# A change to a kernel

A Trainium2 kernel in raw Bass. Each change is traced through the code before it is run; then its result is given, and at the end why.

## The inputs

From the reference program:

~~~python
kernel_name = 'mk_adj_resnorm_d1_adj_r2_8d99d3'
~~~

The reference program's inputs, by name, type and shape:

~~~text
x: float32 [2048, 256]
adj: int32 [2048, 2048]
nodemask: int32 [2048]
L0_gnn_h_target: float32 [2048, 256]
L0_gnn_ln1_scale: float32 [256]
L0_gnn_ln1_bias: float32 [256]
L0_gnn_Wq: float32 [256, 256]
L0_gnn_bq: float32 [256]
L0_gnn_Wk: float32 [256, 256]
L0_gnn_bk: float32 [256]
L0_gnn_Wv: float32 [256, 256]
L0_gnn_bv: float32 [256]
L0_gnn_Wo: float32 [256, 256]
L0_gnn_bo: float32 [256]
L0_gnn_ln2_scale: float32 [256]
L0_gnn_ln2_bias: float32 [256]
L0_gnn_W1: float32 [256, 1024]
L0_gnn_W2: float32 [1024, 256]
~~~

## The kernel

This version passes the check below. Parts that the changes do not touch are left out, as marked.

~~~python
from contextlib import ExitStack
import concourse.bass as bass
from concourse import mybir
ALU = mybir.AluOpType
ACT = mybir.ActivationFunctionType
AX = mybir.AxisListType
F32 = mybir.dt.float32
F16 = mybir.dt.float16
BF16 = mybir.dt.bfloat16
I32 = mybir.dt.int32
U32 = mybir.dt.uint32
P = 128
EPS = 1e-5
# ... lines 14 to 16 left out
def graph_attention(nc, x, adj, nodemask, h_target, ln1_scale, ln1_bias, Wq, bq, Wk, bk, Wv, bv, Wo, bo,
                    ln2_scale, ln2_bias, W1, W2, out):
    N, D = x.shape
    H = 8
    HD = D // H
    DF = W1.shape[1]
    TILES = N // P
    DK = D // P
    FK = DF // P
    CH = 512
    CT = CH // P
    CHUNKS = N // CH
    Q_SCALE = 1.0 / float(HD) ** 0.5
    KV = 2 * D
    TAB = 2 * D
    SLOTS = [16, 8, 7, 6, 5, 5, 5, 4, 4, 4, 3, 3, 3, 2, 2, 2]
# ... lines 33 to 35 left out
    ORDER = list(range(TILES - 1, -1, -1))
    PICKS = 16
    EXT = 2 + PICKS
    COLS = sum(2 + s for s in SLOTS)
    col_of = [sum(2 + s for s in SLOTS[:i]) for i in range(TILES)]
# ... lines 41 to 52 left out
    TR = 13
    CR = 3
# ... lines 55 to 62 stand in the diff
    RING_BEGIN = 16
    KV_SLOTS = TILES
    WARM = 32
    HALF = N // 2
    HPG = 4
# ... lines 68 to 72 left out
    with ctx:
        def sb(name, shape, dt=F32):
            return ctx.enter_context(nc.sbuf_tensor(name, shape, dt))
        def sem(name):
            return ctx.enter_context(nc.semaphore(name))
# ... lines 78 to 81 left out
        ident = sb("ident", [P, P])
        minus_half = sb("minus_half", [P, 8])
# ... lines 84 to 93 left out
        node = sb("node", [P, TILES])
# ... lines 95 to 106 stand in the diff
        cand = sb("cand", [P, 2, SEGS * 8])
# ... lines 108 to 120 left out
        places = sb("places", [P, COLS], U32)
# ... lines 122 to 131 left out
        tab = sb("tab", [P, TR, TAB])
        wq_sb = sb("wq_sb", [P, DK, D])
# ... lines 134 to 155 left out
        arena = sb("arena", [P, RING * KV])
        at = 0
# ... lines 158 to 161 left out
        at = RING_BEGIN * KV
        adj_sb = [arena[:, at:at + N].bitcast(I32), w1_sb[:, :, :].rearrange("p k n -> p (k n)").bitcast(I32),
                  w2_sb[:, :, :].rearrange("p k n -> p (k n)").bitcast(I32), arena[:, at + N:at + 2 * N].bitcast(I32),
                  own_t[:, :, :, :].rearrange("p r k n -> p (r k n)").bitcast(I32),
                  gelu_t[:, :, :, :].rearrange("p r f n -> p (r f n)").bitcast(I32)]
        assert len(adj_sb) == AR
# ... lines 168 to 173 stand in the diff
        at += CELLS * P // 2
        spread = arena[:, at:at + CELLS * COLS // 2].bitcast(F16).rearrange("p (c n) -> p c n", c=CELLS)
        at += CELLS * COLS // 2
        bits = arena[:, at:at + UB * P].bitcast(I32).rearrange("p (b n) -> p b n", b=UB)
        at += UB * P
        vals = arena[:, at:at + UB * P].rearrange("p (b n) -> p b n", b=UB)
        at += UB * P
# ... lines 181 to 190 stand in the diff
        at += KV
        key_rows = tab_flat[:, at:at + N // 2].bitcast(BF16)
        at += N // 2
        assert at <= TR * TAB
        kv_ring = arena[:, :].rearrange("p (r n) -> p r n", r=RING)
        dense_logits = arena[:, 0:LR * N].rearrange("p (r n) -> p r n", r=LR)
        q_rows = arena[:, 0:2 * N].rearrange("p (t n) -> p t n", t=TILES)
# ... lines 198 to 201 left out
        at = (LR + 4) * N
# ... lines 203 to 231 left out
        bkv_loaded = sem("bkv_loaded")
# ... lines 233 to 239 stand in the diff
        rows_copied = sem("rows_copied")
        const_step = sem("const_step")
# ... lines 242 to 247 left out
        stat_step = sem("stat_step")
        var_ready = sem("var_ready")
        rstd_step = sem("rstd_step")
        rstd_ready = sem("rstd_ready")
        normed = sem("normed")
        h_turned = sem("h_turned")
# ... lines 254 to 285 left out
        def pieces_of(m):
            edge = SLOTS[ORDER[m]]
# ... lines 288 to 293 stand in the diff
        shifted = sem("shifted")
# ... lines 295 to 340 left out
        lone_waits = {eng.engine: sem(f"lone_waits_{n}") for n, eng in (("sp", nc.sync), ("dve", nc.vector), ("pool", nc.gpsimd))}
# ... lines 342 to 362 left out
        def own_of(n):
            return n if n < TILES else n + TILES
# ... lines 365 to 375 left out
        KEYS, VALUES = 0, 1
        stretches = [(KEYS, 0, a, b) for a, b in pieces_of(0)]
        for m in range(TILES):
            if m + 1 < TILES:
                stretches += [(KEYS, m + 1, a, b) for a, b in pieces_of(m + 1)]
            stretches += [(VALUES, m, a, b) for a, b in pieces_of(m)]
        def work_in(stretch):
# ... lines 383 to 394 stand in the diff
        first_use = {}
        for step, some in edge_work.items():
            for stage, m, a, _ in some:
                if stage == KEYS and a == 0:
                    first_use[m] = step
        own_work = {}
        for step in range(-LEAD, TILES + 1):
# ... lines 402 to 413 left out
        stat_groups, group_at, column_of = [], {}, {}
# ... lines 415 to 421 left out
        for lo in (0, TILES):
# ... lines 423 to 434 left out
        def edge_rows(m):
            return kv_ring[:, ring_at[m]:ring_at[m] + SLOTS[ORDER[m]], :]
        def node_of(n):
            if n >= TILES:
                return node[:, n - TILES:n - TILES + 1]
            at = col_of[ORDER[n]] + 1
            return place_value[:, at:at + 1]
# ... lines 442 to 451 stand in the diff
                sp.dma_start(adj_sb[t % AR], adj[t * P:(t + 1) * P, :]).then_inc(adj_loaded[t % AR], 16)
            def save_kv(t):
                sp.wait_ge(kv_read, t + 2)
                sp.dma_start(kv_dram[1 + t * P:1 + (t + 2) * P, :].rearrange("(i p) n -> p i n", p=P),
                             kv_out[:, t:t + 2, :]).then_inc(kv_saved, 16)
            load_x(0)
            for w, a in enumerate((ln1_scale, ln1_bias)):
                sp.dma_start(ln1_col[:, w, :], a.rearrange("(k p) -> p k", p=P),
                             allow_slow_non_contiguous=True).then_inc(ln_loaded, 16)
# ... lines 461 to 473 stand in the diff
            for dst, a in ((bqo[:, 0:D], bq), (bqo[:, D:KV], bo)):
                sp.dma_start(dst, a.rearrange("(a n) -> a n", a=1)).then_inc(bias_loaded, 16)
            for t in range(12, TILES):
# ... lines 477 to 485 stand in the diff
            wait_marked(sp, TILES - 1)
# ... lines 487 to 532 left out
        def _(pool):
            pool.memset(ident[:, :], 0.0).then_inc(const_step, 1)
            pool.wait_ge(const_step, 1)
            pool.affine_select(out=ident[:, :], in_=ident[:, :], compare_op=ALU.not_equal, fill=1.0, base=0,
                               pattern=[[-1, P]], channel_multiplier=1).then_inc(const_step, 1)
            pool.wait_ge(const_step, 2)
            pool.memset(minus_half[:, :], -0.5).then_inc(ident_ready, 1)
# ... lines 540 to 551 stand in the diff
                    if t > 0:
                        pool.wait_ge(v_added, t)
# ... lines 554 to 565 stand in the diff
            pool.wait_ge(const_ready, 1)
            rsqrt1(1)
            pool.wait_ge(rstd_ready, 2)
            pool.tensor_copy(key_rows[32:33, :], row_number[:, 1, :]).then_inc(const_ready, 1)
            pool.wait_ge(const_ready, 2)
            pool.memset(key_rows[64:65, :], float((2 ** UB - 1) * KEY)).then_inc(const_ready, 1)
            pool.wait_ge(const_ready, 3)
            pool.memset(code_weights[:, :], 0.0).then_inc(const_step, 1)
            for b in range(UB):
                pool.wait_ge(const_step, 6 + b)
                pool.affine_select(out=code_weights[:, :], in_=code_weights[:, :], compare_op=ALU.not_equal,
                                   fill=-float(KEY * 2 ** b), base=-b, pattern=[[-UB, CW]],
                                   channel_multiplier=1).then_inc(const_step, 1)
            pool.wait_ge(const_step, 6 + UB)
            pool.memset(ones_bf[:, :], 1.0).then_inc(bias_ready, 1)
# ... lines 581 to 588 stand in the diff
                               pattern=[[1, P]], channel_multiplier=-1).then_inc(const_step, 1)
            pool.iota(numbers[:, :], pattern=[[1, P]], base=0, channel_multiplier=0).then_inc(const_step, 1)
            pool.iota(classes[:, :], pattern=[[-1, NCLS]], base=CLASSES[0], channel_multiplier=0).then_inc(const_step, 1)
            pool.iota(target_number[:, :], pattern=[[CH, QUARTERS], [1, UB]], base=0,
                      channel_multiplier=UB).then_inc(const_step, 1)
            pool.memset(mean_ones[:, :], 1.0 / N).then_inc(const_step, 1)
            pool.memset(row_zero[:, :], 0.0).then_inc(const_step, 1)
            for k, places_of_class in enumerate(ROOM):
                pool.memset(room[:, k:k + 1], float(places_of_class)).then_inc(const_step, 1)
            pool.wait_ge(const_step, 13 + UB + NCLS)
# ... lines 599 to 604 left out
            pool.tensor_scalar(bqo[:, 0:D], bqo[:, 0:D], Q_SCALE, None, ALU.mult).then_inc(bias_step, 1)
# ... lines 606 to 614 left out
            def fetch(m, j):
                i = ORDER[m]
# ... lines 617 to 623 stand in the diff
                    pool.indirect_dma_start(tab[:, m % TR, :], None, tab_dram[:, :], at).then_inc(own_gathered[m % OWN_RING], 16)
                else:
# ... lines 626 to 631 left out
                        pool.wait_ge(context_ready, ring_free[m])
# ... lines 633 to 638 stand in the diff
                    pool.wait_ge(y_sum_ready, TILES)
# ... lines 640 to 643 left out
                pool.dma_start(tab[:, r, :], tab_dram[t * P:(t + 1) * P, :]).then_inc(rows_loaded[o % OWN_RING], 16)
            def rsqrt_group(key):
# ... lines 646 to 648 left out
                pool.tensor_tensor(rstd_late[:, a:b], var_late[:, a:b], minus_half[:, 0:b - a], ALU.pow).then_inc(rstd_late_ready, 1)
# ... lines 650 to 658 left out
            def finish(lo):
                hi = lo + TILES
                for s in range(lo - LEAD, hi + 1):
                    step = s - lo
                    begin = fetched_by[step - 1] if step > -LEAD else 0
                    middle = (begin + fetched_by[step]) // 2 if step > -LEAD else fetched_by[step]
                    if lo == 0:
                        for m, j in rows_to_fetch[begin:middle]:
                            fetch(m, j)
                    else:
                        for m in own_work[step]:
                            fetch_dense(own_of(lo + m))
                    if (lo, step) in group_at:
                        rsqrt_group((lo, step))
# ... lines 673 to 678 stand in the diff
                    pool.wait_ge(y_saved[r], 16 * (hi // YR))
# ... lines 680 to 693 left out
        def _(pe):
            pe.wait_ge(ident_ready, 1)
            def turn_rows(c):
                pe.wait_ge(normed, CT * (c + 1))
                for half in range(2):
                    n = 2 * c + half
                    if n >= 2:
                        pe.wait_ge(h_copied, DK * (n - 1))
# ... lines 702 to 708 stand in the diff
                    t = CT * c + i
                    pe.wait_ge(h_copied, DK * (t // 2 + 1))
                    if t >= 2:
                        pe.wait_ge(kv_read, t - 1)
                    if t == 0:
                        pe.wait_ge(wkv_loaded, 32)
                    for k in range(DK):
                        mm = pe.matmul(proj_ps[i % 2], h_t[:, c % 2, k, i * P:(i + 1) * P], wkv[:, k, :],
                                       start=(k == 0), stop=(k == DK - 1))
                    mm.then_inc(projected, 1)
            def make_keys(q):
                if q == 0:
                    pe.wait_ge(const_ready, 5)
                wait_marked(pe, QT * q + QT - 1)
                for n in range(QK):
                    if q > 0:
                        pe.wait_ge(keys_read, QK * (q - 1) + n + 1)
                    if q == QUARTERS - 1 and n == QK - 1:
                        pe.wait_ge(mean_copied, 1)
                    pe.matmul(code_ps[n], ones_bf[:, :], key_rows[:, n * CH:(n + 1) * CH], start=True, stop=False,
                              skip_group_check=True)
                    for j in range(QT):
                        mm = pe.matmul(code_ps[n][CW * j:CW * (j + 1), :], code_weights[:, :],
                                       edges[:, (QT * q + j) % ER, n * CH:(n + 1) * CH], start=False, stop=True,
                                       skip_group_check=True)
                    mm.then_inc(coded, 1)
# ... lines 735 to 739 left out
            for _ in range(WARM):
                pe.transpose(banks[7][:, 0:P], ident[:, :], ident[:, :])
            turn_rows(0)
            pe.wait_ge(node_ready, 1)
            pe.transpose(banks[7][:, 0:TILES], node_rows[:, :], ident[0:TILES, 0:TILES]).then_inc(node_turned, 1)
# ... lines 745 to 759 stand in the diff
            pe.wait_ge(classed, 1)
# ... lines 761 to 770 left out
            def turn_tally():
                pe.wait_ge(tally_ready, 1)
                pe.transpose(tally_ps[0:1, 0:P], tally_row[:, :], ident[:, :]).then_inc(tally_turned, 1)
# ... lines 774 to 841 left out
            def finish(lo):
                hi = lo + TILES
                for s in range(lo - LEAD, hi):
                    own_now = [own_of(lo + m) for m in own_work[s - lo - 1]] if s > lo - LEAD else []
# ... lines 846 to 875 left out
            with pe.Else():
# ... lines 877 to 889 left out
                def score_half(t, h, half, first):
                    rows = slice(HD * (h % HPG), HD * (h % HPG + 1))
# ... lines 892 to 895 left out
                    for n in range(HALF // CH):
                        col = half * HALF + n * CH
# ... lines 898 to 968 left out
                for t in range(TILES):
                    for k in range(DK):
                        if t * DK + k >= 2:
                            pe.wait_ge(ctxt_kept, t * DK + k - 1)
                        pe.transpose(banks[k][:, 0:P], ctx_rows[:, t, k * P:(k + 1) * P], ident[:, :]).then_inc(ctxt_back, 1)
# ... lines 974 to 977 left out
        def _(act):
# ... lines 979 to 987 stand in the diff
                for half in range(2):
                    act.wait_ge(h_turned, 2 * c + half + 1)
                    for k in range(DK):
                        act.activation(h_t[:, c % 2, k, half * 2 * P:(half + 1) * 2 * P],
                                       turn_ps[half][:, 2 * k * P:2 * (k + 1) * P], ACT.Identity,
                                       bias=ln1_col[:, 1, k:k + 1], scale=ln1_col[:, 0, k:k + 1]).then_inc(h_copied, 1)
            def find_edges(t):
                act.wait_ge(adj_loaded[t % AR], 16 * (t // AR + 1))
                edges_free(act, t)
                if t == ER - QT:
                    act.wait_ge(const_ready, 2)
                act.activation(edges[:, t % ER, :], adj_sb[t % AR], ACT.Relu, bias=1.0, scale=-STEEP,
                               accum_out=tally[:, 0, t:t + 1]).then_inc(edges_ready, 1)
            def count(t):
# ... lines 1002 to 1004 left out
                act.activation(no_use, edges[:, t % ER, :], ACT.Identity, bias=0.0, scale=1.0,
# ... lines 1006 to 1008 left out
            for dst, a in ((bkv_bc[:, 0:D], bk), (bkv_bc[:, D:KV], bv)):
                act.dma_start(dst, a.partition_broadcast(P)).then_inc(bkv_loaded, 16)
# ... lines 1011 to 1033 stand in the diff
            act.wait_ge(mean_projected, 1)
            act.copy(row_zero[:, D:KV], mean_ps[0:1, 0:D]).then_inc(mean_copied, 1)
# ... lines 1036 to 1039 left out
            def copy_context(n):
                if n >= 2:
                    act.wait_ge(attn_ready, n - 1)
                if n < TILES:
                    act.wait_ge(ctxt_turned, n + 1)
                    act.copy(ctx_t[:, n % 2, :, :].rearrange("p k n -> p (k n)"), ctxt_ps[:, 0:D]).then_inc(ctxt_copied, 1)
# ... lines 1046 to 1051 stand in the diff
                act.activation(part, part, ACT.Exp).then_inc(exp_done, 1)
# ... lines 1053 to 1058 left out
            def normalise_own(o):
                act.wait_ge(shift_late_ready, group_of["own", o] + 1)
                at = column_of["own", o]
                rows = tab[:, o % TR, 0:D]
                act.activation(rows, rows, ACT.Identity, bias=shift_late[:, at:at + 1],
                               scale=rstd_late[:, at:at + 1]).then_inc(own_normed, 1)
            def copy_own(o):
# ... lines 1066 to 1074 left out
                for k in range(DK):
                    act.activation(own_t[:, o % OWN_RING, k, :], own_ps[:, k * P:(k + 1) * P], ACT.Identity,
                                   bias=ln1_col[:, 1, k:k + 1], scale=ln1_col[:, 0, k:k + 1]).then_inc(own_copied, 1)
            def copy_query(o):
                act.wait_ge(query_projected, o + 1)
                if QR <= o < TILES:
                    act.wait_ge(shifted, o - QR + 1)
                elif TILES + QR <= o < 2 * TILES:
                    act.wait_ge(query_saved, 16 * (o - QR - TILES + 1))
                act.copy(query[:, o % QR, :], own_ps[:, D:KV]).then_inc(query_ready, 1)
            def normalise_res(n):
# ... lines 1086 to 1089 left out
                act.activation(h2[:, n % 2, :], attn_ps[:, 0:D], ACT.Identity, bias=shift_late[:, at:at + 1],
                               scale=rstd_late[:, at:at + 1]).then_inc(h2_ready, 1)
            def normalise_y(n):
# ... lines 1093 to 1096 left out
                act.activation(y_out[:, n % YR, :], y_sum[:, n % 2, :], ACT.Identity, bias=shift_late[:, at:at + 1],
                               scale=rstd_late[:, at:at + 1]).then_inc(y_ready, 1)
            def copy_h2(n):
# ... lines 1100 to 1102 left out
                for k in range(DK):
                    act.activation(h2_t[:, n % 2, k, :], h2t_ps[:, k * P:(k + 1) * P], ACT.Identity,
                                   bias=ln2_col[:, 1, k:k + 1], scale=ln2_col[:, 0, k:k + 1]).then_inc(h2_copied, 1)
            def finish(lo):
                hi = lo + TILES
                for s in range(lo - LEAD, hi + 1):
# ... lines 1109 to 1127 stand in the diff
                        copy_h2(s + 1)
                    for o in own_now[1:]:
                        copy_own(o)
                        copy_query(o)
                    for m in own_work[s - lo]:
                        normalise_own(own_of(lo + m))
                act.wait_ge(y_ready, hi)
# ... lines 1135 to 1139 left out
            with act.Else():
# ... lines 1141 to 1150 left out
                def dense_exponential(t, h, first):
# ... lines 1152 to 1154 left out
                    act.activation(dense_logits[:, h % LR, :], dense_logits[:, h % LR, :], ACT.Exp, bias=negmax[:, h:h + 1],
                                   scale=1.0, accum_out=sums[:, h:h + 1]).then_inc(probs_ready, 1)
# ... lines 1157 to 1193 left out
        @block.vector
# ... lines 1195 to 1212 stand in the diff
                    dve.wait_ge(projected, t + 1)
                    dve.scalar_tensor_tensor(out=kv_out[:, t, :], in0=proj_ps[i % 2], scalar=node[:, t:t + 1],
                                             in1=bkv_bc, op0=ALU.mult, op1=ALU.add).then_inc(kv_read, 1)
# ... lines 1216 to 1226 left out
            def split_keys(q):
# ... lines 1228 to 1236 left out
                dve.tensor_tensor(vals[:, :, :], bits[:, :, :],
                                  cand_source[:, :].rearrange("p (a n) -> p a n", a=1).to_broadcast([P, UB, SEGS * 8]),
                                  ALU.mult).then_inc(pick_step, 1)
# ... lines 1240 to 1249 left out
                    dve.max(ext[:, UB * q + b, 10:18], vals[:, b, :]).then_inc(pick_step, 1)
# ... lines 1251 to 1278 stand in the diff
            compare(15)
            dve.wait_ge(const_ready, 6)
            dve.tensor_copy(ext[:, :, 0], target_number[:, :]).then_inc(small_ready, 1)
            dve.wait_ge(target_loaded, 16)
# ... lines 1283 to 1293 left out
            dve.tensor_reduce(tally[:, 1, :], found[:, :, :], AX.X, ALU.add).then_inc(pick_step, 1)
# ... lines 1295 to 1357 left out
            def weigh_keys(m, a, b):
# ... lines 1359 to 1375 left out
                col = col_of[i] + 3
# ... lines 1377 to 1395 left out
            def weigh_values(m, a, b):
# ... lines 1397 to 1419 left out
                if b < edge:
                    dve.tensor_tensor(before, before, other, ALU.add).then_inc(weigh_step, 1)
                    weighed += 1
                else:
                    if m >= CR:
                        dve.wait_ge(ctxt_turned, m - CR + 1)
                    dve.tensor_tensor(context[:, m % CR, :], before, other, ALU.add).then_inc(context_ready, 1)
            def weigh_edges(some):
                for stage, m, a, b in some:
                    if stage == KEYS:
                        weigh_keys(m, a, b)
                    else:
# ... lines 1432 to 1437 stand in the diff
                                         in1=tab_of(n)[:, D:TAB], op0=ALU.mult, op1=ALU.add).then_inc(y_sum_ready, 1)
            def wait_own(o):
                if o < TILES:
                    dve.wait_ge(own_gathered[o % OWN_RING], 16 * (o // OWN_RING + 1))
# ... lines 1442 to 1444 left out
            def take_stats(key, own, n_res, n_y):
                nonlocal stats_taken
                g = group_at[key]
                a, b = stat_groups[g]
                begin = stats_taken
                rows = []
                for i, o in enumerate(own):
                    wait_own(o)
                    rows.append((stats_own[:, i, :], column_of["own", o]))
                    dve.bn_stats(stats_own[:, i, :], tab[:, o % TR, 0:D]).then_inc(stats_done, 1)
                if n_y is not None:
                    dve.wait_ge(y_sum_ready, n_y + 1)
                    rows.append((stats_late[:, 1, :], column_of["y", n_y]))
                    dve.bn_stats(stats_late[:, 1, :], y_sum[:, n_y % 2, :]).then_inc(stats_done, 1)
                if n_res is not None:
                    dve.wait_ge(attn_ready, n_res + 1)
                    rows.append((stats_late[:, 0, :], column_of["res", n_res]))
                    dve.bn_stats(stats_late[:, 0, :], attn_ps[:, 0:D]).then_inc(stats_done, 1)
                for i, (found_stats, column) in enumerate(rows):
                    dve.wait_ge(stats_done, begin + i + 1)
                    dve.bn_aggr(moments_late[:, column, :], found_stats).then_inc(moments_done, 1)
                stats_taken += len(rows)
                dve.wait_ge(moments_done, stats_taken)
                dve.tensor_scalar(var_late[:, a:b], moments_late[:, a:b, 1], EPS, None, ALU.add).then_inc(centred, 1)
            def make_shift(key):
                g = group_at[key]
                a, b = stat_groups[g]
                dve.wait_ge(rstd_late_ready, g + 1)
                dve.scalar_tensor_tensor(out=shift_late[:, a:b], in0=moments_late[:, a:b, 0], scalar=-1.0,
                                         in1=rstd_late[:, a:b], op0=ALU.mult, op1=ALU.mult).then_inc(shift_late_ready, 1)
            def finish(lo):
# ... lines 1476 to 1495 stand in the diff
            finish(0)
# ... lines 1497 to 1500 left out
            with dve.Else():
                def make_mask(t, first):
# ... lines 1503 to 1505 left out
                    dve.tensor_scalar(mask_sb, adj_tile, 0.0, NEG, ALU.is_equal, ALU.mult).then_inc(mask_ready, 1)
# ... lines 1507 to 1528 left out
                def normalise(n, g, saved):
                    if saved is not None:
                        dve.wait_ge(ctx_saved, saved)
                    dve.wait_ge(ctx_back, n + 1)
                    dve.tensor_reduce(ctx_sum[:, :, :], back_ps[:, :].rearrange("p (h j d) -> p h d j", h=HPG, j=HPG), AX.X,
                                      ALU.add).then_inc(ctx_step, 1)
                    dve.reciprocal(recip[:, :], sums[:, g * HPG:(g + 1) * HPG]).then_inc(ctx_step, 1)
                    dve.wait_ge(ctx_step, 2 * n + 2)
                    for i in range(HPG):
                        last = dve.tensor_scalar(ctx_norm[:, (g * HPG + i) * HD:(g * HPG + i + 1) * HD], ctx_sum[:, i, :],
                                                 recip[:, i:i + 1], None, ALU.mult)
                    last.then_inc(ctx_ready, 1)
# ... lines 1541 to 1596 left out
~~~

## The check

Each version is built for the chip and then run in the instruction-level simulator with its race detector on. The run must end, and the outputs must be finite and agree with the reference within bounds. A version can fail by a data race, a semaphore race, a deadlock, NaN or inf, wrong values, a read of memory that it has not written, or a refusal by the build. The simulator fills memory that was never written with NaN and refuses most reads of bytes that still belong to an earlier tile.

## Change 1, to the kernel above

~~~diff
--- before.py
+++ after.py
@@ -55,8 +55,10 @@
     YR = 2
     QR = 6
     OWN_RING = 8
-    LEAD = 5
-    EDGES_LEAD = 3
+    LEAD = 6
+    EDGES_LEAD = 4
+    RAMP = 0.35
+    DIRECT = 4
     PIECE = 5
     FIRST_ROWS, STEP_ROWS = 6, 6.5
     RING = 52
@@ -95,12 +97,12 @@
         node_target = sb("node_target", [P, QUARTERS, UB], I32)
         ln1_col = sb("ln1_col", [P, 2, DK])
         ln2_col = sb("ln2_col", [P, 2, DK])
-        stats = sb("stats", [P, 2, CT, 6])
-        moments = sb("moments", [P, 2, CT, 2])
-        minus_mean = sb("minus_mean", [P, 2, CT])
-        var_eps = sb("var_eps", [P, 2, CT])
-        rstd = sb("rstd", [P, 2, CT])
-        shift = sb("shift", [P, 2, CT])
+        stats = sb("stats", [P, CHUNKS, CT, 6])
+        moments = sb("moments", [P, CHUNKS, CT, 2])
+        minus_mean = sb("minus_mean", [P, CHUNKS, CT])
+        var_eps = sb("var_eps", [P, CHUNKS, CT])
+        rstd = sb("rstd", [P, CHUNKS, CT])
+        shift = sb("shift", [P, CHUNKS, CT])
         v_total = sb("v_total", [P, D])
         row_zero = sb("row_zero", [1, KV])
         bias_rows = sb("bias_rows", [P, KV], BF16)
@@ -168,6 +170,8 @@
         at += 2 * N
         kv_out = arena[:, at:at + KV_SLOTS * KV].rearrange("p (r n) -> p r n", r=KV_SLOTS)
         at += KV_SLOTS * KV
+        h_t = arena[:, at:at + 2 * DK * CH].rearrange("p (r k n) -> p r k n", r=2, k=DK)
+        at += 2 * DK * CH
         hi_hot = arena[:, at:at + CELLS * TILES].rearrange("p (c n) -> p c n", c=CELLS)
         at += CELLS * TILES
         lo_hot = arena[:, at:at + CELLS * P // 2].bitcast(F16).rearrange("p (c n) -> p c n", c=CELLS)
@@ -181,10 +185,8 @@
         assert at <= RING * KV
         tab_flat = tab[:, :, :].rearrange("p r n -> p (r n)")
         at = 0
-        tok = tab_flat[:, at:at + 2 * CT * D].rearrange("p (r c d) -> p r c d", r=2, c=CT)
-        at += 2 * CT * D
-        h_t = tab_flat[:, at:at + 2 * DK * CH].rearrange("p (r k n) -> p r k n", r=2, k=DK)
-        at += 2 * DK * CH
+        tok = tab_flat[:, at:at + CHUNKS * CT * D].rearrange("p (r c d) -> p r c d", r=CHUNKS, c=CT)
+        at += CHUNKS * CT * D
         wkv = tab_flat[:, at:at + DK * KV].rearrange("p (k n) -> p k n", k=DK)
         at += DK * KV
         bkv_bc = tab_flat[:, at:at + KV]
@@ -233,7 +235,7 @@
         wq_loaded = sem("wq_loaded")
         late_loaded = sem("late_loaded")
         bias_loaded = sem("bias_loaded")
-        x_loaded = [sem(f"x_loaded{r}") for r in range(2)]
+        x_loaded = [sem(f"x_loaded{c}") for c in range(CHUNKS)]
         node_loaded = sem("node_loaded")
         target_loaded = sem("target_loaded")
         adj_loaded = [sem(f"adj_loaded{r}") for r in range(AR)]
@@ -288,6 +290,7 @@
             parts = (edge + PIECE - 1) // PIECE
             return [(edge * k // parts, edge * (k + 1) // parts) for k in range(parts)]
         gathered = [[sem(f"gathered{m}_{a}") for a, _ in pieces_of(m)] for m in range(TILES)]
+        x_gathered = sem("x_gathered")
         own_gathered = [sem(f"own_gathered{r}") for r in range(OWN_RING)]
         rows_loaded = [sem(f"rows_loaded{r}") for r in range(OWN_RING)]
         score_step = sem("score_step")
@@ -383,12 +386,14 @@
             stage, m, a, b = stretch
             return (0.6 * (b - a) + 0.1 + (0.7 if b == SLOTS[ORDER[m]] else 0.0) if stage == KEYS else
                     0.6 * (b - a) + (0.65 if a == 0 else 0.35))
+        def steps_until(step):
+            return RAMP * (min(step, -1) + EDGES_LEAD + 1) + max(step + 1, 0)
         all_work = sum(work_in(w) for w in stretches)
         edge_work, work_done = {}, 0.0
         for step in range(-LEAD, TILES + 1):
-            target = all_work * min(1.0, (step + EDGES_LEAD + 1) / (TILES + EDGES_LEAD - 2))
+            target = all_work * min(1.0, steps_until(step) / steps_until(TILES - 3))
             edge_work[step] = []
-            while step >= -EDGES_LEAD and stretches and (any(w[0] == VALUES and w[1] <= step + 2 for w in stretches) or
+            while step >= -EDGES_LEAD and stretches and (any(w[1] <= step + (3 if w[0] == VALUES else 4) for w in stretches) or
                                  work_done + work_in(stretches[0]) / 2 < target):
                 work_done += work_in(stretches[0])
                 edge_work[step].append(stretches.pop(0))
@@ -442,10 +447,7 @@
         @block.sync
         def _(sp):
             def load_x(c):
-                if c >= 2:
-                    sp.wait_ge(h_turned, 2 * (c - 1))
-                sp.dma_start(tok[:, c % 2, :, :], x.rearrange("(c t p) d -> p c t d", p=P, t=CT)[:, c, :, :]).then_inc(
-                    x_loaded[c % 2], 16)
+                sp.dma_start(tok[:, c, :, :], x.rearrange("(c t p) d -> p c t d", p=P, t=CT)[:, c, :, :]).then_inc(x_loaded[c], 16)
             def load_adj(t):
                 if t >= AR:
                     wait_marked(sp, t - AR)
@@ -461,13 +463,14 @@
             sp.dma_start(node_i[:, :], nodemask.rearrange("(t p) -> t p", p=P)).then_inc(node_loaded, 16)
             load_adj(0)
             load_x(1)
-            for t in range(1, 4):
+            load_adj(1)
+            load_adj(2)
+            load_x(2)
+            load_adj(3)
+            load_x(3)
+            for t in range(4, 9):
                 load_adj(t)
-            load_x(2)
-            load_adj(4)
-            load_adj(5)
-            load_x(3)
-            for t in range(6, 12):
+            for t in range(9, 12):
                 load_adj(t)
             sp.dma_start(node_target[:, :, :], nodemask.rearrange("(q u b) -> u q b", q=QUARTERS, b=UB),
                          allow_slow_non_contiguous=True).then_inc(target_loaded, 16)
@@ -477,9 +480,9 @@
                 load_adj(t)
             for t in range(0, TILES, 2):
                 save_kv(t)
+            sp.dma_start(wq_sb[:, :, :], Wq.rearrange("(k p) n -> p k n", p=P)).then_inc(wq_loaded, 16)
             for w, a in enumerate((h_target, x)):
                 sp.dma_start(tab_dram[:, w * D:(w + 1) * D], a[:, :]).then_inc(rows_copied, 16)
-            sp.dma_start(wq_sb[:, :, :], Wq.rearrange("(k p) n -> p k n", p=P)).then_inc(wq_loaded, 16)
             for w, a in enumerate((ln2_scale, ln2_bias)):
                 sp.dma_start(ln2_col[:, w, :], a.rearrange("(k p) -> p k", p=P),
                              allow_slow_non_contiguous=True).then_inc(late_loaded, 16)
@@ -540,12 +543,9 @@
             pool.wait_ge(ident_ready, 1)
             def rsqrt1(c):
                 pool.wait_ge(var_ready, 2 * c + 2)
-                if c >= 2:
-                    pool.wait_ge(normed, CT * (c - 1))
-                pool.tensor_tensor(rstd[:, c % 2, :], var_eps[:, c % 2, :], minus_half[:, 0:CT], ALU.pow).then_inc(rstd_step, 1)
+                pool.tensor_tensor(rstd[:, c, :], var_eps[:, c, :], minus_half[:, 0:CT], ALU.pow).then_inc(rstd_step, 1)
                 pool.wait_ge(rstd_step, c + 1)
-                pool.tensor_tensor(shift[:, c % 2, :], minus_mean[:, c % 2, :], rstd[:, c % 2, :],
-                                   ALU.mult).then_inc(rstd_ready, 1)
+                pool.tensor_tensor(shift[:, c, :], minus_mean[:, c, :], rstd[:, c, :], ALU.mult).then_inc(rstd_ready, 1)
             def add_v(c):
                 for t in range(CT * c, CT * (c + 1)):
                     pool.wait_ge(kv_read, t + 1)
@@ -554,12 +554,12 @@
                         pool.tensor_tensor(v_total[:, :], v_total[:, :], kv_out[:, t, D:KV], ALU.add).then_inc(v_added, 1)
                     else:
                         pool.tensor_copy(v_total[:, :], kv_out[:, t, D:KV]).then_inc(v_added, 1)
+            pool.memset(key_rows, 0.0).then_inc(const_step, 1)
             pool.iota(row_number[:, 0, :], pattern=[[UB * UB, N // (UB * UB)], [0, UB * UB]], base=0,
                       channel_multiplier=0).then_inc(const_step, 1)
             pool.iota(row_number[:, 1, :], pattern=[[0, N // (UB * UB)], [1, UB * UB]], base=1,
                       channel_multiplier=0).then_inc(const_step, 1)
             rsqrt1(0)
-            pool.memset(key_rows, 0.0).then_inc(const_step, 1)
             pool.wait_ge(const_step, 5)
             pool.wait_ge(rstd_ready, 1)
             pool.tensor_copy(key_rows[0:1, :], row_number[:, 0, :]).then_inc(const_ready, 1)
@@ -581,8 +581,8 @@
             pool.wait_ge(bias_ready, 1)
             pool.sem_inc(const_ready, 2)
             rsqrt1(2)
+            rsqrt1(3)
             add_v(0)
-            rsqrt1(3)
             pool.memset(below[:, :], 1.0).then_inc(const_step, 1)
             pool.wait_ge(const_step, 7 + UB)
             pool.affine_select(out=below[:, :], in_=below[:, :], compare_op=ALU.is_gt, fill=0.0, base=0,
@@ -617,7 +617,10 @@
                 col = col_of[i] + (0 if j < 0 else 2 + j)
                 at = bass.IndirectOffsetOnAxis(ap=places[:, col:col + 1], axis=0)
                 if j < 0:
-                    if m == 0:
+                    if m < DIRECT:
+                        pool.indirect_dma_start(tab[:, m, 0:D], None, h_target[:, :], at).then_inc(own_gathered[m], 16)
+                        return
+                    if m == DIRECT:
                         pool.wait_ge(rows_copied, 32)
                     if m >= TR:
                         pool.wait_ge(y_sum_ready, m - TR + 1)
@@ -633,6 +636,10 @@
                     piece = [k for k, (a, b) in enumerate(pieces_of(m)) if a <= j < b][0]
                     pool.indirect_dma_start(kv_ring[:, ring_at[m] + j, :], None, kv_dram[:, :], at).then_inc(
                         gathered[m][piece], 16)
+            def fetch_x(m):
+                col = col_of[ORDER[m]]
+                at = bass.IndirectOffsetOnAxis(ap=places[:, col:col + 1], axis=0)
+                pool.indirect_dma_start(tab[:, m, D:TAB], None, x[:, :], at).then_inc(x_gathered, 16)
             def fetch_dense(o):
                 t, r = o % TILES, o % TR
                 if o - TR < TILES:
@@ -673,6 +680,8 @@
                     if lo == 0:
                         for m, j in rows_to_fetch[middle:fetched_by[step]]:
                             fetch(m, j)
+                    if lo == 0 and 0 <= s + DIRECT - 1 < DIRECT:
+                        fetch_x(s + DIRECT - 1)
                     if s > lo:
                         save(s - 1)
                 for r in range(YR):
@@ -702,7 +711,7 @@
                     for k in range(DK):
                         for i in range(2):
                             mm = pe.transpose(turn_ps[half][:, (2 * k + i) * P:(2 * k + i + 1) * P],
-                                              tok[:, c % 2, 2 * half + i, k * P:(k + 1) * P], ident[:, :])
+                                              tok[:, c, 2 * half + i, k * P:(k + 1) * P], ident[:, :])
                     mm.then_inc(h_turned, 1)
             def project(c, some):
                 for i in some:
@@ -745,15 +754,17 @@
             project(0, range(2))
             turn_rows(1)
             project(0, range(2, CT))
-            project(1, range(CT))
             pe.wait_ge(node_ready, 2)
             make_keys(0)
+            project(1, range(CT))
             turn_rows(2)
-            project(2, range(CT))
+            project(2, range(2))
             make_keys(1)
+            project(2, range(2, CT))
             turn_rows(3)
-            project(3, range(CT))
+            project(3, range(2))
             make_keys(2)
+            project(3, range(2, CT))
             project_mean()
             make_keys(3)
             classes_flat = in_class[:, :, :].rearrange("p k c -> p (k c)")
@@ -979,9 +990,8 @@
             def normalise(c):
                 act.wait_ge(rstd_ready, c + 1)
                 for i in range(CT):
-                    rows = tok[:, c % 2, i, :]
-                    act.activation(rows, rows, ACT.Identity, bias=shift[:, c % 2, i:i + 1],
-                                   scale=rstd[:, c % 2, i:i + 1]).then_inc(normed, 1)
+                    rows = tok[:, c, i, :]
+                    act.activation(rows, rows, ACT.Identity, bias=shift[:, c, i:i + 1], scale=rstd[:, c, i:i + 1]).then_inc(normed, 1)
             def copy_turned(c):
                 if c >= 2:
                     act.wait_ge(projected, CT * (c - 1))
@@ -1011,23 +1021,26 @@
             act.wait_ge(ident_ready, 1)
             act.activation(top[:, 0:CT], minus_half[:, 0:CT], ACT.Identity)
             normalise(0)
+            find_edges(0)
             act.wait_ge(ln_loaded, 16 * N_LN)
             copy_turned(0)
-            find_edges(0)
+            find_edges(1)
+            find_edges(2)
             normalise(1)
-            find_edges(1)
+            find_edges(3)
             copy_turned(1)
-            find_edges(2)
-            find_edges(3)
+            find_edges(4)
             normalise(2)
-            find_edges(4)
+            find_edges(5)
             copy_turned(2)
-            find_edges(5)
             find_edges(6)
             normalise(3)
             find_edges(7)
             copy_turned(3)
-            for t in range(8, TILES):
+            find_edges(8)
+            find_edges(9)
+            find_edges(10)
+            for t in range(11, TILES):
                 if t not in COMPARED:
                     find_edges(t)
             act.wait_ge(const_ready, 6)
@@ -1046,6 +1059,9 @@
                 else:
                     t = n - TILES
                     act.copy(ctx_t[:, n % 2, :, :], q_t[:, :, t * P:(t + 1) * P]).then_inc(ctxt_copied, 1)
+            def copy_contexts(n, lo, hi):
+                if lo <= n < hi:
+                    copy_context(n)
             def exponential(m):
                 act.wait_ge(shifted, m + 1)
                 part = logits[:, m % 3, 0:SLOTS[ORDER[m]], :]
@@ -1109,19 +1125,23 @@
                     own_now = [own_of(lo + m) for m in own_work[s - lo - 1]] if s > lo - LEAD else []
                     for o in own_now[:1]:
                         copy_own(o)
-                    if lo <= s + 2 < hi:
-                        copy_context(s + 2)
                     if lo <= s < hi:
+                        copy_contexts(s + 2, lo, hi)
                         gelu(s, 0)
                         gelu(s, 1)
                     if lo == 0:
                         for stage, m, _, b in edge_work[s]:
                             if stage == KEYS and b == SLOTS[ORDER[m]]:
                                 exponential(m)
+                    if s < lo:
+                        for o in own_now[:1]:
+                            copy_query(o)
+                        copy_contexts(s + 2, lo, hi)
                     if lo <= s + 1 < hi:
                         normalise_res(s + 1)
-                    for o in own_now[:1]:
-                        copy_query(o)
+                    if s >= lo:
+                        for o in own_now[:1]:
+                            copy_query(o)
                     if s > lo:
                         normalise_y(s - 1)
                     if lo <= s + 1 < hi:
@@ -1195,18 +1215,15 @@
         def _(dve):
             dve.wait_ge(ident_ready, 1)
             def unit_stats(c):
-                r = c % 2
-                dve.wait_ge(x_loaded[r], 16 * (c // 2 + 1))
+                dve.wait_ge(x_loaded[c], 16)
                 for i in range(CT):
-                    dve.bn_stats(stats[:, r, i, :], tok[:, r, i, :]).then_inc(stat_step, 1)
+                    dve.bn_stats(stats[:, c, i, :], tok[:, c, i, :]).then_inc(stat_step, 1)
                 dve.wait_ge(stat_step, 2 * CT * c + CT)
                 for i in range(CT):
-                    dve.bn_aggr(moments[:, r, i, :], stats[:, r, i, :]).then_inc(stat_step, 1)
+                    dve.bn_aggr(moments[:, c, i, :], stats[:, c, i, :]).then_inc(stat_step, 1)
                 dve.wait_ge(stat_step, 2 * CT * c + 2 * CT)
-                if c >= 2:
-                    dve.wait_ge(rstd_ready, c - 1)
-                dve.tensor_scalar(var_eps[:, r, :], moments[:, r, :, 1], EPS, None, ALU.add).then_inc(var_ready, 1)
-                dve.tensor_scalar(minus_mean[:, r, :], moments[:, r, :, 0], -1.0, None, ALU.mult).then_inc(var_ready, 1)
+                dve.tensor_scalar(var_eps[:, c, :], moments[:, c, :, 1], EPS, None, ALU.add).then_inc(var_ready, 1)
+                dve.tensor_scalar(minus_mean[:, c, :], moments[:, c, :, 0], -1.0, None, ALU.mult).then_inc(var_ready, 1)
             def add_bias(c, some):
                 for i in some:
                     t = CT * c + i
@@ -1251,28 +1268,32 @@
             def pick_all(q):
                 for n in range(QK):
                     pick_bank(q, n)
+            unit_stats(0)
             dve.wait_ge(node_loaded, 16)
             dve.tensor_scalar(node_rows[:, :], node_i[:, :], 1.0, None, ALU.is_equal).then_inc(node_ready, 1)
-            unit_stats(0)
             unit_stats(1)
             dve.wait_ge(node_turned, 1)
             dve.tensor_copy(node[:, :], banks[7][:, 0:TILES]).then_inc(node_ready, 1)
+            unit_stats(2)
             dve.wait_ge(node_ready, 2)
             dve.wait_ge(bkv_loaded, 32)
-            add_bias(0, range(CT))
-            unit_stats(2)
-            add_bias(1, range(CT))
+            add_bias(0, range(2))
+            unit_stats(3)
+            add_bias(0, range(2, CT))
             pick_all(0)
+            add_bias(1, range(2))
             split_keys(0)
             list_edges(0)
-            unit_stats(3)
-            add_bias(2, range(CT))
+            add_bias(1, range(2, CT))
+            add_bias(2, range(2))
             pick_all(1)
+            add_bias(2, range(2, CT))
             split_keys(1)
             list_edges(1)
-            add_bias(3, range(CT))
+            add_bias(3, range(2))
             compare(11)
             pick_all(2)
+            add_bias(3, range(2, CT))
             compare(13)
             split_keys(2)
             list_edges(2)
@@ -1432,6 +1453,8 @@
                         weigh_values(m, a, b)
             def add_x(n):
                 dve.wait_ge(ff_ready, n + 1)
+                if n == 0:
+                    dve.wait_ge(x_gathered, 16 * DIRECT)
                 if n >= 2:
                     dve.wait_ge(y_ready, n - 1)
                 dve.scalar_tensor_tensor(out=y_sum[:, n % 2, :], in0=ff_ps[:, 0:D], scalar=node_of(n),
@@ -1476,20 +1499,23 @@
                 hi = lo + TILES
                 for s in range(lo - LEAD, hi + 1):
                     edges_now = edge_work[s - lo] if lo == 0 else []
-                    weigh_edges(edges_now[:len(edges_now) // 2])
+                    early = 0 if s < lo else len(edges_now) // 2
+                    middle = len(edges_now) // 2 if s < lo else len(edges_now)
+                    key = (lo, s - lo)
+                    weigh_edges(edges_now[:early])
                     if lo == 0 and s == -EDGES_LEAD:
                         sum_tally()
                     if lo == 0 and s == 1 - EDGES_LEAD:
                         set_flag()
                     if s > lo:
                         add_x(s - 1)
-                    n_res = s + 1 if lo <= s + 1 < hi else None
-                    n_y = s - 1 if s > lo else None
-                    if (lo, s - lo) in group_at:
-                        take_stats((lo, s - lo), [own_of(lo + m) for m in own_work[s - lo]], n_res, n_y)
-                    weigh_edges(edges_now[len(edges_now) // 2:])
-                    if (lo, s - lo) in group_at:
-                        make_shift((lo, s - lo))
+                    if key in group_at:
+                        take_stats(key, [own_of(lo + m) for m in own_work[s - lo]],
+                                   s + 1 if lo <= s + 1 < hi else None, s - 1 if s > lo else None)
+                    weigh_edges(edges_now[early:middle])
+                    if key in group_at:
+                        make_shift(key)
+                    weigh_edges(edges_now[middle:])
                 dve.wait_ge(shift_late_ready, group_of["y", hi - 1] + 1)
             dve.wait_ge(wq_loaded, 16)
             dve.tensor_scalar(wq_sb[:, :, :], wq_sb[:, :, :], Q_SCALE, None, ALU.mult).then_inc(wq_ready, 1)
~~~

### Trace

1. Hunks in order.
- LEAD 5→6, EDGES_LEAD 3→4, new RAMP, DIRECT.
- `stats`…`shift`: first index 2→CHUNKS.
- `h_t` moves from `tab` to `arena`; `tok` grows to CHUNKS slots.
- `x_loaded` per chunk; new semaphore `x_gathered`.
- `edge_work` gets a ramp and new deadlines.
- SP: `load_x` loses its wait; adjacency and x loads reordered; the `wq_sb` load precedes the `tab_dram` copies.
- Pool: `rsqrt1` per chunk; `key_rows` memset moved up; `rsqrt1(3)` before `add_v(0)`; own rows m<4 gathered straight from `h_target`; `fetch_x` fills `tab[:, m, D:TAB]`.
- PE, ACT, DVE prologues reordered; `copy_contexts`; `add_x` waits for `x_gathered`; DVE `finish` splits edge work differently.

2. Sizes. `rsqrt1(0..3)` and CHUNKS=N/512 fit N=2048, TILES=16. A full PSUM bank in `turn_ps` and `proj_ps` fits D=256, KV=TAB=512. `tab` has 13·512=6656 words: `tok` 4096, `wkv` 1024 (5120), `bkv_bc` 512 (5632), `key_rows` 1024 (6656). It fits exactly, and `wkv`, `bkv_bc`, `key_rows` keep their places. Small tables grow by 2·4·(6+2+1+1+1+1)·4=384 bytes per partition.

3. Arena: 52·512=26624 words. Start 8192, +4096=12288, `kv_out` to 20480, `h_t` to 22528. COLS=32+79=111, so the three cell tables cost 135.5 words per cell; with UB=4, `bits` and `vals` take 1024. That leaves 3072, or 22 cells. CELLS is on a left-out line; 16 or 18 (EXT) would fit. The assert is not shown to fail.

4. Does anything else touch the new `h_t` bytes, ring rows 40 to 43? Gathers into `kv_ring` need `kv_dram`, written from `kv_out` after `kv_read`. `kv_read` 16 follows `projected` 16, hence PE's last read of `h_t`. The cell tables lie beyond it. `copy_turned(c)` still waits `projected >= 4(c-1)` for its two slots. Closed by the data chain, although the fetch waits are left out.

5. Removed waits. `tok[:, c]`, `stats[:, c]`, `var_eps[:, c]`, `rstd[:, c]` and `shift[:, c]` are each written for one chunk only, so the waits on `h_turned`, `normed` and `rstd_ready` guarded reuse that no longer exists. `x_loaded[c]` reaches 16 from one DMA and is waited at 16. `stat_step` counts for c=0: 4, 8; c=3: 28, 32, unchanged.

6. Pool constants. After `const_step` 2, the memset gives 3 and the two iotas 4 and 5, then `wait_ge(const_step, 5)`. The copy into `key_rows[0:1]` follows both memset and iota. Is `rsqrt1(3)` before `add_v(0)` a cycle? It needs `unit_stats(3)`, before which DVE needs from PE only `node_turned`, which PE gives before `project(0)`, and `projected` 2. PE gives `projected` 2 from chunk 0, needing `rsqrt1(0)`. No cycle.

7. PE/ACT/DVE prologue by hand. `project(0)` t=2, 3 need `kv_read` 1, 2 from `add_bias(0, range(2))`. `make_keys(0)` needs marks 0..3; ACT reaches `find_edges(3)` after `normalise(1)`, which needs only Pool and DVE statistics. DVE `pick_all(0)` needs `projected` 4 before it, and PE has given it. `project(1)` t=6 needs `kv_read` 5, from `add_bias(1, range(2))` after `pick_all(0)`; `make_keys(0)` precedes `project(1)`, so that moves. t=8 and t=9 need 7 and 8, from `add_bias(1, range(2, CT))`.

8. Middle and end. `make_keys(1)` needs mark 7: `find_edges(7)` precedes `copy_turned(3)`, while PE's `turn_rows(3)` comes after `make_keys(1)`; good. t=10, 11 need 9, 10 from `add_bias(2, range(2))`, before `pick_all(1)`. t=12 needs 11: the second half after `pick_all(1)`. `make_keys(2)` needs mark 11: `compare(11)` follows `add_bias(3, range(2))`, which needs `projected` 14, issued before `make_keys(2)`. t=14, 15 need 13, 14, given. `add_bias(3, range(2, CT))` after `pick_all(2)` closes it. ACT still runs t=0..10 in rising order, so the `ER - QT` guard holds; `edges_free` is left out.

9. PSUM: `proj_ps[i % 2]` still has `kv_read >= t-1` before each overwrite; turn banks still wait `h_copied >= DK*(n-1)`. `banks[7]` is read by DVE before `node_ready` 2, and PE waits for that before `make_keys(0)`.

10. Direct gathers: m=0..3 write `tab[:, m, 0:D]` from input `h_target`, so no `rows_copied` is needed; m=4 waits 32 before any `tab_dram` read, and Pool issues later ones after it. The semaphore `own_gathered[m]` equals `own_gathered[m % 8]` for m<4. Do these bytes still hold `tok`? Places come after the whole edge listing, and `kv_read`, observed by Pool in `add_v`, follows PE's reads of `tok`.

11. `fetch_x`: s=-3..0 gives m=0..3, writing the D:TAB half, disjoint from `normalise_own`'s 0:D. Four DMAs share `x_gathered`, but the one wait asks 64, the full total; the Trainium skill's DMA page warns of shared semaphores only where a smaller count can be met by a mix. `add_x(0)` at DVE step 1 waits; n=1..3 follow on DVE. Slot 0 is reused by m=13 after `y_sum_ready` 1.

12. Can `fetch_x(3)`, late in Pool step 0, be blocked by something after `add_x(0)`? `FIRST_ROWS, STEP_ROWS = 6, 6.5` suggests about 45 rows fetched by step 0, around m=8 or 9, before the ring wraps at m=10 and re-enters used rows at m=13. The exact `fetched_by` lines are left out; no blocking shows.

13. Edge schedule. total work ≈120.7; `steps_until(13)`=15.4. Step -4: k0 (2.0 of target 2.7). Step -3: k1, v0. Step -2: k2, v1; step -1: k3, v2; step 0: k4, v3. ACT's `copy_context(0)` at s=-2 needs v0, done at -3. DVE's `take_stats` at s=-1 needs `attn_ready` 1, thus context 0, ready. Query 0 copied at -5 if its own work is at -6; `copy_query` already followed `exponential` before. About one new own row per step, so `stats_own` is not pressed.

14. Late: m=15's rows, near Pool step 6, need about ten contexts; v9 is forced by DVE step 6, and for s>=0 `middle` is all edges, before `make_shift`. Pool waiting there before `rsqrt_group(6)` is released. The last step forces everything left.

15. Weighing: no certain fault. The riskiest access is the early gather into `tab` over former `tok`, closed by the `kv_read` chain, and `fetch_x`, closed by `dve.wait_ge(x_gathered, 16 * DIRECT)`. Residual risk is a deadlock in left-out schedule lines. Forecast: it passes.

Verdict before the run: it passes the check (chance of passing: 75 in 100).

### Result

The version passed the check.

## Why change 1 passed

A near version failed with a semaphore race:

~~~text
SemaphoreRace: DVE (I-6727) waits for semaphore $184 x_gathered >= 16, which can be met by Pool (I-540) (incremented it to 16) and also by Pool (I-567) (incremented it to 32): on hardware the wait may pass after either.
~~~

From that version to this one (the hunks that bear on the fault; 17 others are left out):

~~~diff
--- before.py
+++ after.py
@@ -688,6 +681,6 @@
                         for m, j in rows_to_fetch[middle:fetched_by[step]]:
                             fetch(m, j)
-                    if lo == 0 and 0 <= s + 1 < DIRECT:
-                        fetch_x(s + 1)
+                    if lo == 0 and 0 <= s + DIRECT - 1 < DIRECT:
+                        fetch_x(s + DIRECT - 1)
                     if s > lo:
                         save(s - 1)
@@ -1461,6 +1454,6 @@
             def add_x(n):
                 dve.wait_ge(ff_ready, n + 1)
-                if n < DIRECT:
-                    dve.wait_ge(x_gathered, 16 * (n + 1))
+                if n == 0:
+                    dve.wait_ge(x_gathered, 16 * DIRECT)
                 if n >= 2:
                     dve.wait_ge(y_ready, n - 1)
~~~

The riskiest place was `x_gathered`: four `fetch_x` gathers share one semaphore. `fetch_x` writes `tab[:, m, D:TAB]`, which `add_x` reads through `tab_of(n)[:, D:TAB]`.

The near version ran `fetch_x(s + 1)` for s = -1..2, and `add_x(n)` waited for `16 * (n + 1)`. Nothing made Pool hold the second gather until DVE had passed the first wait or until the first gather had completed, so the message says `x_gathered >= 16` "can be met by" Pool I-540 (16) "and also by" Pool I-567 (32). Likely these are `fetch_x(0)` and `fetch_x(1)`, waited on in `add_x(0)`.

The rule is in the message. The Trainium skill's page on DMA gives its ground: engines finish independently, so a later DMA's increments can fill an earlier count.

The passing version waits once, under `if n == 0:`, for `16 * DIRECT` = 64. Four gathers of 16 total exactly 64, so the count needs every gather complete; `add_x(1)` to `add_x(3)` follow on DVE.

The earlier index `s + DIRECT - 1` issues all four at s = -3..0, before Pool's `save(0)` at s = 1. With the old index, the last gather would fall at s = 2, behind `save(0)`. That would likely deadlock a wait for 64 (not run; `save` is left out).

The trace in hindsight. The forecast was right. Step 11 decided it: "the one wait asks 64, the full total".

Step 11 is too narrow in "only where a smaller count can be met by a mix": the page also says one semaphore per in-flight slot, not one per stream.

Step 12 is off in "around m=8 or 9": by slot sums, 45 rows fall in m=10 with own rows counted (42 through m=9, 48 through m=10), or in m=12 without. On either count some rows of m=10 are fetched by step 0, so "before the ring wraps at m=10" does not hold either. `fetched_by` is left out, so this was a guess.

Steps 3, 4, 10, 12 and 14 rested partly on left-out lines. The pass settles their doubts about CELLS at the build, and those about slot reuse and deadlock in the simulator; on these two it settles nothing about the chip.

To carry over. When several DMAs that may be in flight together increment one semaphore, check that each wait on it asks for the total of all issued, save those whose increments are ordered after the wait or after the increments it counts, and that every counted one is issued before anything that depends on that wait.
